# Mamba stage: the gating product gets its own step in the schedule, and the second-half output projections of the previous group run later

A Trainium2 kernel in raw Bass, reviewed for correctness before it was run.

## The reference

~~~python
import numpy as np
import jax
import jax.numpy as jnp
def _softmax(x, axis=-1):
    return jax.nn.softmax(x, axis=axis)
def _gelu(x):
    return jax.nn.gelu(x, approximate=True)
def _silu(x):
    return jax.nn.silu(x)
def _sigmoid(x):
    return jax.nn.sigmoid(x)
def _layernorm(x, axis=-1, eps=1e-05):
    m = jnp.mean(x, axis=axis, keepdims=True)
    v = jnp.var(x, axis=axis, keepdims=True)
    return (x - m) / jnp.sqrt(v + eps)
def _scatter_add(tgt, idx, src, axis=0):
    return tgt.at[idx].add(src)
def _segment_sum(src, seg, n):
    return jax.ops.segment_sum(src, seg, n)
kernel_name = 'mk_macaron_d2_jaxref_r8_ecf07e'
def setup_inputs(seed: int=0):
    np.random.seed(seed)
    _w = jnp.asarray
    def _L0_attn_setup():
        import jax, jax.numpy as jnp
        import numpy as np
        H = 32
        DN = 128
        DR = 64
        DV = 128
        DQ = DN + DR
        HID = 512
        NEG_INF = -1e+30
        key = jax.random.key(seed)
        k0, k1, k2, k3 = jax.random.split(key, 4)
        B, S = (4, 128)
        hidden_states = jax.random.normal(k0, (B, S, HID), dtype=jnp.float32)
        wq = jax.random.normal(k1, (HID, H * DQ), dtype=jnp.float32) * 0.02
        wkv = jax.random.normal(k2, (HID, H * (DN + DV) + DR), dtype=jnp.float32) * 0.02
        wo = jax.random.normal(k3, (H * DV, HID), dtype=jnp.float32) * 0.02
        return {'hidden_states': hidden_states, 'wq': wq, 'wkv': wkv, 'wo': wo}
    _L0_attn_in = _L0_attn_setup()
    def _L0_ffn_setup():
        import jax, jax.numpy as jnp
        import numpy as np
        TOP_K = 2
        key = jax.random.key(seed)
        k0, k1, k2 = jax.random.split(key, 3)
        B, S, D, H, E = (4, 256, 512, 512, 8)
        sc = 1.0 / np.sqrt(D).astype(np.float32)
        x = jax.random.normal(k0, (B, S, D), dtype=jnp.float32)
        W_gate = jax.random.normal(k1, (D, E), dtype=jnp.float32) * sc
        b_gate = jnp.zeros((E,), dtype=jnp.float32)
        W_e = jax.random.normal(k2, (E, D, H), dtype=jnp.float32) * sc
        b_e = jnp.zeros((E, H), dtype=jnp.float32)
        return {'x': x, 'W_gate': W_gate, 'b_gate': b_gate, 'W_e': W_e, 'b_e': b_e}
    _L0_ffn_in = _L0_ffn_setup()
    def _L1_attn_setup():
        import jax, jax.numpy as jnp
        import numpy as np
        from jax import lax
        H = 64
        P = 64
        N = 128
        G = 8
        K = 4
        D_MODEL = 512
        I = H * P
        GN = G * N
        CONV_DIM = I + 2 * GN
        PROJ = I + CONV_DIM + H
        EPS = 1e-05
        GROUP_SIZE = I // G
        def _reference_tuple_inner(hidden_states, in_proj_w, conv_weight, conv_bias, dt_bias, A_log, D, norm_weight, out_proj_w):
            B, L, _ = hidden_states.shape
            proj = jnp.einsum('bld,pd->blp', hidden_states, in_proj_w)
            gate = proj[..., :I]
            hbc = proj[..., I:I + CONV_DIM]
            dt = proj[..., -H:]
            pad = jnp.pad(hbc, ((0, 0), (K - 1, 0), (0, 0)))
            conv = conv_bias
            for k in range(K):
                conv = conv + pad[:, k:k + L, :] * conv_weight[:, k]
            xBC = jax.nn.silu(conv)
            x = xBC[..., :I].reshape(B, L, H, P)
            Bm = xBC[..., I:I + GN].reshape(B, L, G, N)
            Cm = xBC[..., I + GN:].reshape(B, L, G, N)
            hpg = H // G
            B_h = jnp.repeat(Bm, hpg, axis=2)
            C_h = jnp.repeat(Cm, hpg, axis=2)
            dt_p = jax.nn.softplus(dt + dt_bias)
            A = -jnp.exp(A_log)
            dA = jnp.exp(dt_p * A)
            dtx = dt_p[..., None] * x
            def step(state, inp):
                dA_t, dtx_t, B_t, C_t = inp
                state = state * dA_t[..., None, None] + dtx_t[..., None] * B_t[:, :, None, :]
                y_t = jnp.einsum('bhpn,bhn->bhp', state, C_t)
                return (state, y_t)
            xs = (jnp.moveaxis(dA, 1, 0), jnp.moveaxis(dtx, 1, 0), jnp.moveaxis(B_h, 1, 0), jnp.moveaxis(C_h, 1, 0))
            state0 = jnp.zeros((B, H, P, N), jnp.float32)
            final_state, ys = lax.scan(step, state0, xs)
            y = jnp.moveaxis(ys, 0, 1) + x * D[None, None, :, None]
            y = y.reshape(B, L, I)
            yg = y.reshape(B, L, G, GROUP_SIZE)
            var = jnp.mean(yg * yg, axis=-1, keepdims=True)
            yn = (yg * lax.rsqrt(var + EPS)).reshape(B, L, I) * norm_weight
            yn = yn * jax.nn.silu(gate)
            out = jnp.einsum('bli,di->bld', yn, out_proj_w)
            conv_state_new = jnp.moveaxis(hbc[:, L - (K - 1):, :], 1, 2)
            return (out, conv_state_new, final_state)
        key = jax.random.key(seed)
        ks = jax.random.split(key, 6)
        B, L = (2, 256)
        s = 0.02
        return {'hidden_states': jax.random.normal(ks[0], (B, L, D_MODEL), jnp.float32), 'in_proj_w': jax.random.normal(ks[1], (PROJ, D_MODEL), jnp.float32) * s, 'conv_weight': jax.random.normal(ks[2], (CONV_DIM, K), jnp.float32) * s, 'conv_bias': jnp.zeros((CONV_DIM,), jnp.float32), 'dt_bias': jnp.ones((H,), jnp.float32), 'A_log': jnp.log(jnp.arange(1, H + 1, dtype=jnp.float32)), 'D': jnp.ones((H,), jnp.float32), 'norm_weight': jnp.ones((I,), jnp.float32), 'out_proj_w': jax.random.normal(ks[3], (D_MODEL, I), jnp.float32) * s}
    _L1_attn_in = _L1_attn_setup()
    def _L1_ffn_setup():
        import jax, jax.numpy as jnp
        import numpy as np
        NUM_EXPERTS = 4
        HIDDEN = 512
        RANK = 8
        ALPHA = 8.0
        SCALE = ALPHA / RANK
        key = jax.random.key(seed)
        ks = jax.random.split(key, 6)
        B, T, H, E, R = (4, 512, HIDDEN, NUM_EXPERTS, RANK)
        x = jax.random.normal(ks[0], (B, T, H), dtype=jnp.float32)
        W_up = jax.random.normal(ks[1], (H, H), dtype=jnp.float32) / np.sqrt(H)
        gate_w = jax.random.normal(ks[2], (E, H), dtype=jnp.float32) / np.sqrt(H)
        expert_bias = jnp.zeros((E,), dtype=jnp.float32)
        lora_A = jax.random.normal(ks[3], (E, R, H), dtype=jnp.float32) / np.sqrt(H)
        lora_B = jax.random.normal(ks[4], (E, H, R), dtype=jnp.float32) * 0.01
        return {'x': x, 'W_up': W_up, 'gate_w': gate_w, 'expert_bias': expert_bias, 'lora_A': lora_A, 'lora_B': lora_B}
    _L1_ffn_in = _L1_ffn_setup()
    _d = {'L0_attn_hidden_states': _L0_attn_in['hidden_states'], 'L0_attn_wq': _L0_attn_in['wq'], 'L0_attn_wkv': _L0_attn_in['wkv'], 'L0_attn_wo': _L0_attn_in['wo'], 'L0_ffn_W_gate': _L0_ffn_in['W_gate'], 'L0_ffn_b_gate': _L0_ffn_in['b_gate'], 'L0_ffn_W_e': _L0_ffn_in['W_e'], 'L0_ffn_b_e': _L0_ffn_in['b_e'], 'L1_attn_in_proj_w': _L1_attn_in['in_proj_w'], 'L1_attn_conv_weight': _L1_attn_in['conv_weight'], 'L1_attn_conv_bias': _L1_attn_in['conv_bias'], 'L1_attn_dt_bias': _L1_attn_in['dt_bias'], 'L1_attn_A_log': _L1_attn_in['A_log'], 'L1_attn_D': _L1_attn_in['D'], 'L1_attn_norm_weight': _L1_attn_in['norm_weight'], 'L1_attn_out_proj_w': _L1_attn_in['out_proj_w'], 'L1_ffn_W_up': _L1_ffn_in['W_up'], 'L1_ffn_gate_w': _L1_ffn_in['gate_w'], 'L1_ffn_expert_bias': _L1_ffn_in['expert_bias'], 'L1_ffn_lora_A': _L1_ffn_in['lora_A'], 'L1_ffn_lora_B': _L1_ffn_in['lora_B']}
    _x0 = _d['L0_attn_hidden_states']
    _d['L0_attn_hidden_states'] = jax.random.normal(jax.random.fold_in(jax.random.key(seed), 1), (1, 1024, 512), dtype=_x0.dtype)
    del _x0
    return _d
def reference(L0_attn_hidden_states, L0_attn_wq, L0_attn_wkv, L0_attn_wo, L0_ffn_W_gate, L0_ffn_b_gate, L0_ffn_W_e, L0_ffn_b_e, L1_attn_in_proj_w, L1_attn_conv_weight, L1_attn_conv_bias, L1_attn_dt_bias, L1_attn_A_log, L1_attn_D, L1_attn_norm_weight, L1_attn_out_proj_w, L1_ffn_W_up, L1_ffn_gate_w, L1_ffn_expert_bias, L1_ffn_lora_A, L1_ffn_lora_B):
    def _L0_attn_ref(hidden_states, wq, wkv, wo):
        import jax, jax.numpy as jnp
        import numpy as np
        H = 32
        DN = 128
        DR = 64
        DV = 128
        DQ = DN + DR
        HID = 512
        NEG_INF = -1e+30
        B, S, D = hidden_states.shape
        q = jnp.einsum('bsd,de->bse', hidden_states, wq).reshape(B, S, H, DQ)
        kv = jnp.einsum('bsd,de->bse', hidden_states, wkv)
        k = kv[..., :H * DN].reshape(B, S, H, DN)
        v = kv[..., H * DN:H * (DN + DV)].reshape(B, S, H, DV)
        scale = DQ ** (-0.5)
        scores = jnp.einsum('bqhd,bkhd->bhqk', q[..., :DN], k) * scale
        causal = jnp.tril(jnp.ones((S, S), dtype=bool))
        scores = jnp.where(causal[None, None], scores, NEG_INF)
        probs = jax.nn.softmax(scores, axis=-1)
        attn = jnp.einsum('bhqk,bkhd->bqhd', probs, v).reshape(B, S, H * DV)
        return jnp.einsum('bse,ed->bsd', attn, wo)
    def _L0_ffn_ref(x, W_gate, b_gate, W_e, b_e):
        import jax, jax.numpy as jnp
        import numpy as np
        TOP_K = 2
        logits = x @ W_gate + b_gate
        _, top_idx = jax.lax.top_k(logits, TOP_K)
        y_all = jax.nn.relu(jnp.einsum('bsd,edh->bseh', x, W_e) + b_e)
        y = jnp.take_along_axis(y_all, top_idx[..., None], axis=2)
        return y.mean(axis=2)
    def _L1_attn_ref(hidden_states, in_proj_w, conv_weight, conv_bias, dt_bias, A_log, D, norm_weight, out_proj_w):
        import jax, jax.numpy as jnp
        import numpy as np
        from jax import lax
        H = 64
        P = 64
        N = 128
        G = 8
        K = 4
        D_MODEL = 512
        I = H * P
        GN = G * N
        CONV_DIM = I + 2 * GN
        PROJ = I + CONV_DIM + H
        EPS = 1e-05
        GROUP_SIZE = I // G
        def _reference_tuple_inner(hidden_states, in_proj_w, conv_weight, conv_bias, dt_bias, A_log, D, norm_weight, out_proj_w):
            B, L, _ = hidden_states.shape
            proj = jnp.einsum('bld,pd->blp', hidden_states, in_proj_w)
            gate = proj[..., :I]
            hbc = proj[..., I:I + CONV_DIM]
            dt = proj[..., -H:]
            pad = jnp.pad(hbc, ((0, 0), (K - 1, 0), (0, 0)))
            conv = conv_bias
            for k in range(K):
                conv = conv + pad[:, k:k + L, :] * conv_weight[:, k]
            xBC = jax.nn.silu(conv)
            x = xBC[..., :I].reshape(B, L, H, P)
            Bm = xBC[..., I:I + GN].reshape(B, L, G, N)
            Cm = xBC[..., I + GN:].reshape(B, L, G, N)
            hpg = H // G
            B_h = jnp.repeat(Bm, hpg, axis=2)
            C_h = jnp.repeat(Cm, hpg, axis=2)
            dt_p = jax.nn.softplus(dt + dt_bias)
            A = -jnp.exp(A_log)
            dA = jnp.exp(dt_p * A)
            dtx = dt_p[..., None] * x
            def step(state, inp):
                dA_t, dtx_t, B_t, C_t = inp
                state = state * dA_t[..., None, None] + dtx_t[..., None] * B_t[:, :, None, :]
                y_t = jnp.einsum('bhpn,bhn->bhp', state, C_t)
                return (state, y_t)
            xs = (jnp.moveaxis(dA, 1, 0), jnp.moveaxis(dtx, 1, 0), jnp.moveaxis(B_h, 1, 0), jnp.moveaxis(C_h, 1, 0))
            state0 = jnp.zeros((B, H, P, N), jnp.float32)
            final_state, ys = lax.scan(step, state0, xs)
            y = jnp.moveaxis(ys, 0, 1) + x * D[None, None, :, None]
            y = y.reshape(B, L, I)
            yg = y.reshape(B, L, G, GROUP_SIZE)
            var = jnp.mean(yg * yg, axis=-1, keepdims=True)
            yn = (yg * lax.rsqrt(var + EPS)).reshape(B, L, I) * norm_weight
            yn = yn * jax.nn.silu(gate)
            out = jnp.einsum('bli,di->bld', yn, out_proj_w)
            conv_state_new = jnp.moveaxis(hbc[:, L - (K - 1):, :], 1, 2)
            return (out, conv_state_new, final_state)
        return _reference_tuple_inner(hidden_states, in_proj_w, conv_weight, conv_bias, dt_bias, A_log, D, norm_weight, out_proj_w)[0]
    def _L1_ffn_ref(x, W_up, gate_w, expert_bias, lora_A, lora_B):
        import jax, jax.numpy as jnp
        import numpy as np
        NUM_EXPERTS = 4
        HIDDEN = 512
        RANK = 8
        ALPHA = 8.0
        SCALE = ALPHA / RANK
        B, T, H = x.shape
        E = gate_w.shape[0]
        x_flat = x.reshape(-1, H)
        logits = x_flat @ gate_w.T + expert_bias
        top1 = jnp.argmax(logits, axis=-1)
        one_hot = jax.nn.one_hot(top1, E, dtype=x_flat.dtype)
        base_out = jnp.einsum('bth,oh->bto', x, W_up)
        z = jnp.einsum('nh,erh->ner', x_flat, lora_A)
        d = jnp.einsum('ner,ehr->neh', z, lora_B) * SCALE
        delta = jnp.einsum('neh,ne->nh', d, one_hot)
        return base_out + delta.reshape(B, T, H)
    x = L0_attn_hidden_states
    x = x + 0.5 * _L0_ffn_ref(_layernorm(x, axis=-1), L0_ffn_W_gate, L0_ffn_b_gate, L0_ffn_W_e, L0_ffn_b_e)
    x = x + _L0_attn_ref(_layernorm(x, axis=-1), L0_attn_wq, L0_attn_wkv, L0_attn_wo)
    x = x + 0.5 * _L0_ffn_ref(_layernorm(x, axis=-1), L0_ffn_W_gate, L0_ffn_b_gate, L0_ffn_W_e, L0_ffn_b_e)
    x = x + 0.5 * _L1_ffn_ref(_layernorm(x, axis=-1), L1_ffn_W_up, L1_ffn_gate_w, L1_ffn_expert_bias, L1_ffn_lora_A, L1_ffn_lora_B)
    x = x + _L1_attn_ref(_layernorm(x, axis=-1), L1_attn_in_proj_w, L1_attn_conv_weight, L1_attn_conv_bias, L1_attn_dt_bias, L1_attn_A_log, L1_attn_D, L1_attn_norm_weight, L1_attn_out_proj_w)
    x = x + 0.5 * _L1_ffn_ref(_layernorm(x, axis=-1), L1_ffn_W_up, L1_ffn_gate_w, L1_ffn_expert_bias, L1_ffn_lora_A, L1_ffn_lora_B)
    return x
_drawn_inputs = setup_inputs
def setup_inputs(seed=0):
    import zlib
    import numpy as np
    out = dict(_drawn_inputs(seed))
    spreads = {'L0_ffn_b_gate': (0.0, 0.1),
     'L0_ffn_b_e': (0.0, 0.1),
     'L1_attn_conv_bias': (0.0, 0.1),
     'L1_attn_dt_bias': (1.0, 0.6),
     'L1_attn_D': (1.0, 0.2),
     'L1_attn_norm_weight': (1.0, 0.2),
     'L1_ffn_expert_bias': (0.0, 0.8)}
    factors = {'L0_attn_wq': 3.645,
     'L1_attn_A_log': 8.0,
     'L1_ffn_gate_w': 4.126,
     'L1_ffn_lora_A': 3.571,
     'L1_ffn_lora_B': 3.498}
    for name, (base, spread) in spreads.items():
        noise = np.random.default_rng([zlib.crc32(name.encode()), seed]).standard_normal(out[name].shape)
        drawn = base * np.exp(spread * noise) if base else spread * noise
        out[name] = jnp.asarray(drawn.astype(out[name].dtype))
    for name, factor in factors.items():
        out[name] = (out[name] * factor).astype(out[name].dtype)
    return out
~~~

## The kernel before

This version passed the check below.

Parts that the change does not touch are left out, as marked.

~~~python
import concourse.bass as bass
from concourse import mybir
from contextlib import ExitStack
F32 = mybir.dt.float32
F32R = mybir.dt.float32r
BF16 = mybir.dt.bfloat16
ALU = mybir.AluOpType
ACT = mybir.ActivationFunctionType
AX = mybir.AxisListType
P = 128
D = 512
S = 1024
T = S // P
C = D // P
HALF = 512
EPS = 1e-5
def build(nc, stages, hidden, wq, wkv, wo, w_gate, b_gate, w_e, b_e, in_proj_w, conv_weight, conv_bias,
          dt_bias, a_log, d_skip, norm_weight, out_proj_w, w_up, gate_w, expert_bias, lora_a, lora_b, out):
    whole = ExitStack()
    with whole:
        def sb(stack, name, shape, dtype=F32):
            return stack.enter_context(nc.sbuf_tensor(name, shape, dtype))
        def sem(stack, name):
            return stack.enter_context(nc.semaphore(name))
# ... lines 25 to 30 left out
        ps = whole.enter_context(nc.psum_tensor("ps", [P, 8, HALF], F32))
# ... lines 32 to 138 left out
        def experts_ffn(tag):
            E, K, SCALE, RING = 8, 2, 0.25, 4
# ... lines 141 to 283 left out
        def attention(tag):
            H, DN, DQ, HP = 32, 128, 192, 2
            TURNS = H // HP
            SCALE = DQ ** -0.5
            RING = 4
            with ExitStack() as st:
# ... lines 290 to 296 left out
                V = [sb(st, f"V_{part}", [P, T, HP * DN], F32R) for part in ("hi", "lo")]
                prob = sb(st, "prob", [P, 2, S])
                PT = [sb(st, f"PT_{part}", [P, T, HALF], F32R) for part in ("hi", "lo")]
# ... lines 300 to 326 left out
                N_UNITS = len(units)
# ... lines 328 to 333 left out
                for u, (hh, qt) in enumerate(units):
                    steps += beside.get(u, [])
                    if u + 2 < N_UNITS:
                        steps.append(("s", u + 2))
                    for k0 in range(0, qt + 1, 4):
                        steps.append(("t", u, k0, min(k0 + 4, qt + 1)))
                    if u + 2 < N_UNITS:
                        steps.append(("e", u + 2))
                    steps += pending
                    pending = [("ol", *pending[1][1:])] if len(pending) == 2 else []
# ... lines 344 to 347 left out
                USES = sum(s[0] in ring_kinds for s in steps)
                SPLITS = sum(s[0] in ("qk", "v", "t") for s in steps)
# ... lines 350 to 587 left out
        def lora_ffn(tag):
            E, R, SCALE = 4, 8, 1.0
            ER = E * R
            GA = E + ER
            RING = 4
            with ExitStack() as st:
# ... lines 594 to 620 left out
                SPLITS = [u for u in uses if u[0] in ("ga", "lb", "up", "z")]
# ... lines 622 to 740 left out
        def mamba(tag):
            H, PD, N, G, K = 64, 64, 128, 8, 4
            I = H * PD
            HG = H // G
            GW = HG * PD
            CT = (I + 2 * G * N) // P
            Q = S // P
            with ExitStack() as st:
# ... lines 749 to 828 left out
                        def _(act):
                            act.wait_ge(pe_step, 1)
                            act.activation(wdtT[0][:, :, :], ps[:, 0, 0:C * H].rearrange("p (c n) -> p c n", c=C), ACT.Copy)\
                               .then_inc(act_step, 1)
                            act.wait_ge(pe_step, 2)
                            act.activation(dtT[:, :].rearrange("p (h n) -> p h n", h=2), ps[0:H, 1:3, :], ACT.Copy)\
                               .then_inc(act_step, 1)
                            act.wait_ge(dve_step, 3)
                            act.activation(u[:, :], mag[:, :], ACT.Exp, scale=-1.0).then_inc(act_step, 1)
                            act.activation(rate[:, :], alog[:, :], ACT.Exp).then_inc(act_step, 1)
                            act.wait_ge(dve_step, 4)
                            act.activation(lnw[:, :], w[:, :], ACT.Ln).then_inc(act_step, 1)
                            act.wait_ge(pe_step, 4)
                            for b, dst in ((4, grown[:, :, :].rearrange(flat)), (5, through[:, :, :].rearrange(flat)), (6, dec[:, :])):
                                act.activation(dst, ps[:, b, :], ACT.Exp).then_inc(act_step, 1)
                        @block.vector
                        def _(dve):
                            dve.wait_ge(act_step, 1)
                            dve.tensor_tensor(wdtT[1][:, :, :], ps[:, 0, 0:C * H].rearrange("p (c n) -> p c n", c=C),
                                              wdtT[0][:, :, :].bitcast(F32), ALU.subtract).then_inc(dve_step, 1)
                            dve.wait_ge(pe_step, 3)
                            dve.wait_ge(loaded, 16 * 8)
                            vq = v[:, :].rearrange("p (q h) -> p q h", h=H)
                            dt_flat = dt[:, :, :].rearrange(flat)
                            n = 1
                            def then(instruction):
                                nonlocal n
                                instruction.then_inc(dve_step, 1)
                                n += 1
                                dve.wait_ge(dve_step, n)
                            then(dve.tensor_tensor(vq, ps[:, 3, :].rearrange("p (q h) -> p q h", h=H),
                                                   dt_b[:, :].unsqueeze(1).to_broadcast([P, Q, H]), ALU.add))
                            then(dve.scalar_tensor_tensor(mag[:, :], v[:, :], -1.0, v[:, :], ALU.mult, ALU.max))
                            dve.wait_ge(act_step, 4)
                            then(dve.tensor_scalar(w[:, :], u[:, :], 1.0, None, ALU.add))
                            then(dve.tensor_scalar(zero[:, :], w[:, :], 1.0, None, ALU.is_equal))
                            dve.wait_ge(act_step, 5)
                            then(dve.tensor_tensor(lnw[:, :], lnw[:, :], zero[:, :], ALU.add))
                            then(dve.tensor_tensor(lnw[:, :], lnw[:, :], u[:, :], ALU.mult))
                            then(dve.scalar_tensor_tensor(w[:, :], w[:, :], -1.0, zero[:, :], ALU.add, ALU.add))
                            then(dve.reciprocal(mag[:, :], w[:, :]))
                            then(dve.tensor_tensor(lnw[:, :], lnw[:, :], mag[:, :], ALU.mult))
                            then(dve.scalar_tensor_tensor(dt_flat, v[:, :], 0.0, lnw[:, :], ALU.max, ALU.add))
                            then(dve.scalar_tensor_tensor(a[:, :, :], dt[:, :, :], -1.0,
                                                          rate[:, :].unsqueeze(1).to_broadcast([P, Q, H]), ALU.mult, ALU.mult))
                            then(dve.tensor_scalar(a[:, :, :].rearrange(flat), a[:, :, :].rearrange(flat), -1e30, None, ALU.max))
                            then(dve.tensor_copy(a_hi[:, :, :], a[:, :, :]))
                            dve.tensor_tensor(a_lo[:, :, :], a[:, :, :], a_hi[:, :, :].bitcast(F32), ALU.subtract)
                            dve.wait_ge(consts, 2)
                            dve.tensor_copy(after_r[:, :], after[:, :])
                            dve.wait_ge(act_step, 8)
                            then(dve.tensor_tensor(to_end[:, :, :].rearrange(flat), dec[:, :], dt_flat, ALU.mult))
                NATS, NB, RING = 14, 4, 4
                nat = [sb(st, f"nat{k}", [P, D]) for k in range(NB)]
                WT = [[sb(st, f"WT{k}_{part}", [P, C, P], F32R) for part in ("hi", "lo")] for k in range(2)]
                WOT = [sb(st, f"WOT_{part}", [P, C, D], F32R) for part in ("hi", "lo")]
                gate = sb(st, "gate", [P, 4, S])
                XT = sb(st, "XT", [P, 6, S])
                raw = sb(st, "conv_raw", [P, K - 1 + S])
                acc = sb(st, "conv_acc", [P, S])
                X = sb(st, "X", [P, 2, GW])
                B = sb(st, "B", [P, 2, N])
                xdt = sb(st, "xdt", [P, GW])
                xend = sb(st, "xend", [P, GW])
                steps_a = [sb(st, f"steps_a_{part}", [P, HG, P], F32R) for part in ("hi", "lo")]
                E = sb(st, "decay", [P, 2, HG, P])
                Gm = sb(st, "Gm", [P, 2, P])
                carried = sb(st, "carried", [P, GW])
                state = sb(st, "state", [P, GW])
                yT = sb(st, "yT", [P, 4, HALF])
                var = sb(st, "m_var", [P, 4])
                rs = sb(st, "m_rs", [P, 2, 4])
                yn = [sb(st, f"yn_{part}", [P, 4, HALF], F32R) for part in ("hi", "lo")]
                def squares(j, k):
                    return XT[:, j, k * HALF:(k + 1) * HALF]
                steps = [("nat", 0), ("sa", 0), ("nat", 1), ("sq", 1)]
                for k in range(6):
                    steps.append(("proj", k, 0))
                    steps += {0: [], 1: [("ss", 1), ("yn", 1)]}.get(k, [("out", 1, k - 2)])
                    steps += [("proj", k, 1), ("nat", k + 2)]
                steps += [("proj", 6, 0), ("silu", 5), ("proj", 6, 1)]
                def prepare(c):
                    return [("xc", c), ("bc", c), ("dec", c, 0), ("dec", c, 1)] + [("sa", c + 1)] * (c + 1 < Q) + [("g", c)]
                steps += prepare(0)
                early = {0: [("nat", 8), ("proj", 7, 0)]}
                beside = {0: [("proj", 7, 1), ("nat", 9)], 1: [("proj", 8, 0)], 2: [("proj", 8, 1), ("proj", 9, 0)],
                          3: [("proj", 9, 1)], 4: [("nat", 10), ("nat", 11)], 5: [("nat", 12), ("nat", 13), ("ss", 0)],
                          6: [("out", 0, 0), ("out", 0, 1)], 7: [("out", 0, 2), ("out", 0, 3)]}
                for c in range(Q):
                    steps += early.get(c, [])
                    if c + 1 < Q:
                        steps += prepare(c + 1)
                    if c:
                        steps.append(("in", c))
                    steps += beside[c]
                    if c + 1 < Q:
                        steps.append(("st", c))
                    if c % 4 == 3:
                        steps.append(("sg", c // 4))
                    steps.append(("y", c))
                    if c == 3:
                        steps.append(("sq", 0))
                    if c == 4:
                        steps.append(("yn", 0))
                ON_PE = ("nat", "proj", "xc", "bc", "dec", "g", "in", "st", "y", "ss", "out")
                ring_of = {"proj": "a", "xc": "a", "bc": "a", "dec": "a"}
                order = {r: [s for s in steps if s[0] in ON_PE and ring_of.get(s[0], "v") == r] for r in "av"}
                at = {s: n for r in order.values() for n, s in enumerate(r)}
                def bank_of(s):
                    r = ring_of.get(s[0], "v")
                    return ps[:, (0 if r == "a" else 4) + at[s] % RING, :]
                def use_before(s):
                    n, per = at[s], len(order[ring_of.get(s[0], "v")])
                    return n - RING if n >= RING else max(m for m in range(per) if m % RING == n % RING) - per
                def yn_cols(t):
                    return [x[:, :, t * P:(t + 1) * P] for x in yn]
                full = {r: Tally(sem(st, f"full_{r}"), len(order[r])) for r in "av"}
                free = {r: Tally(sem(st, f"free_{r}"), len(order[r])) for r in "av"}
                nat_loaded = [Tally(sem(st, f"nat_loaded{k}"), len(range(k, NATS, NB)), 16) for k in range(NB)]
                nat_hi = Tally(sem(st, "nat_hi"), NATS)
                taps = Tally(sem(st, "taps"), 6 * (K - 1))
                raw_copied = Tally(sem(st, "raw_copied"), 12)
                silu_done = Tally(sem(st, "silu_done"), 6)
                steps_a_ready = Tally(sem(st, "steps_a_ready"), Q)
                x_scaled = Tally(sem(st, "x_scaled"), 2 * Q)
                mixed = Tally(sem(st, "mixed"), Q)
                state_kept = Tally(sem(st, "state_kept"), Q - 2)
                squared = Tally(sem(st, "squared"), 8)
                gate_done = Tally(sem(st, "m_gate_done"), 2)
                rs_ready = Tally(sem(st, "m_rs_ready"), 2)
                gated = Tally(sem(st, "m_gated"), 8)
                yn_hi = Tally(sem(st, "yn_hi"), 2)
                yn_lo = Tally(sem(st, "yn_lo"), 2)
                zeroed = sem(st, "m_zeroed")
                tail_full = sem(st, "m_tail_full")
                tail_var = sem(st, "m_tail_var")
                tallies = {
                    "pe": [full["a"], full["v"]],
                    "act": [free["a"], nat_hi, raw_copied, silu_done, squared, gate_done, yn_hi],
                    "dve": [free["v"], taps, mixed, state_kept, gated, yn_lo],
                    "pool": [steps_a_ready, x_scaled, rs_ready],
                }
                bc8 = [P, HG, PD]
                def heads(t):
                    return t.rearrange("p (h d) -> p h d", h=HG)
                def of_group(t, i, c):
                    return t[:, c, bass.ds(i * HG, HG)]
                def nat_dst(n):
                    if n < 10:
                        return lambda b: b.rearrange("p (c n) -> p c n", c=C), [x[:, :, :] for x in WT[n % 2]]
                    k = n - 10
                    return lambda b: b.rearrange("p (c n) -> p c n", c=C), [x[:, :, k * P:(k + 1) * P] for x in WOT]
                with nc.Block() as block:
                    @block.sync
                    def _(sp):
                        with sp.Fori(0, G) as i:
                            for n in range(NATS):
                                for m in {9: (10,), 10: ()}.get(n, (n,)):
                                    full["v"].wait(sp, i, at[("nat", m - NB)] if m >= NB else
                                                   at[("nat", [x for x in range(NATS) if x % NB == m % NB][-1])] - len(order["v"]))
                                if n < 4:
                                    src = in_proj_w[bass.ds(i * GW + (I + n * P), P), :]
                                elif n < 6:
                                    src = in_proj_w[bass.ds(i * N + (2 * I + (n - 4) * G * N), P), :]
                                elif n < 10:
                                    src = in_proj_w[bass.ds(i * GW + (n - 6) * P, P), :]
                                else:
                                    src = out_proj_w[(n - 10) * P:(n - 9) * P, bass.ds(i * GW, GW)]
                                nat_loaded[n % NB].mark(sp.dma_start(nat[n % NB][:, :], src))
                    @block.tensor
                    def _(pe):
                        for x in tallies["pe"]:
                            x.start(pe)
                        pe.wait_ge(zeroed, 2)
                        with pe.Fori(0, G) as i:
                            for s in steps:
                                kind, k = s[0], s[1]
                                if kind not in ON_PE:
                                    continue
                                r = ring_of.get(kind, "v")
                                free[r].wait(pe, i, use_before(s))
                                b = bank_of(s)
                                if kind == "nat":
                                    pe.wait_ge(nat_loaded[k % NB].sem, i * (nat_loaded[k % NB].per * 16) + (k // NB + 1) * 16)
                                    for c in range(C):
                                        last = pe.transpose(b[:, c * P:(c + 1) * P], nat[k % NB][:, c * P:(c + 1) * P],
                                                            ident[:, :])
                                elif kind == "proj":
                                    free["v"].wait(pe, i, at[("nat", k)])
                                    for c in range(C):
                                        last = mm3(pe, b, [x[:, c, :] for x in WT[k % 2]],
# ... lines 1020 to 1047 left out
                                elif kind == "y":
# ... lines 1049 to 1052 left out
                                    for j in range(4):
# ... lines 1054 to 1059 left out
                                        if k:
                                            last = pe.matmul(cols, carried[:, j * P:(j + 1) * P], ident[:, :],
                                                             start=False, stop=True, skip_group_check=True)
                                elif kind == "ss":
                                    squared.wait(pe, i, 4 * (1 - k) + 3)
                                    for t in range(4):
# ... lines 1066 to 1089 left out
                    def _(act):
# ... lines 1091 to 1093 left out
                        with act.Fori(0, G) as i:
                            for s in steps:
                                kind, k = s[0], s[1]
                                b = bank_of(s) if s in at else None
                                if kind in ring_of:
                                    full["a"].wait(act, i, at[s])
                                if kind == "nat":
                                    full["v"].wait(act, i, at[s])
                                    if k < 10:
                                        if k >= 2:
                                            full["a"].wait(act, i, at[("proj", k - 2, 1)])
                                    elif k == 10:
                                        full["v"].wait(act, i, at[("out", 1, 3)])
                                    src, dst = nat_dst(k)
                                    nat_hi.mark(act.activation(dst[0], src(b), ACT.Copy))
                                elif kind == "proj" and k >= 6:
                                    yn_lo.wait(act, i, 0)
                                    free["a"].mark(act.activation(gate[:, k - 6, s[2] * HALF:(s[2] + 1) * HALF], b, ACT.Copy))
                                elif kind == "sg":
                                    half = gate[:, :, k * HALF:(k + 1) * HALF]
                                    free["a"].wait(act, i, at[("proj", 9, 1)])
                                    gate_done.mark(act.activation(half, half, ACT.Silu))
                                elif kind == "proj":
                                    j, h = k, s[2]
                                    ct = i * 4 + j if j < 4 else i + (I // P + (j - 4) * G)
# ... lines 1119 to 1126 left out
                                    if h == 1 and j < 5:
                                        taps.wait(act, i, (K - 1) * (j + 1) - 1)
                                        if j == 0:
                                            full["v"].wait(act, i, at[("ss", 1)])
                                        silu_done.mark(act.activation(XT[:, j, :], acc[:, :], ACT.Silu))
                                elif kind == "silu":
                                    taps.wait(act, i, (K - 1) * (k + 1) - 1)
                                    silu_done.mark(act.activation(XT[:, k, :], acc[:, :], ACT.Silu))
# ... lines 1135 to 1141 left out
                                elif kind == "dec":
                                    if k >= 2 and s[2] == 0:
                                        full["v"].wait(act, i, at[("y", k - 2)])
                                    free["a"].mark(act.activation(
                                        E[:, k % 2, 4 * s[2]:4 * s[2] + 4, :].rearrange("p h t -> p (h t)"), b, ACT.Exp))
                                elif kind == "sq":
                                    free["v"].wait(act, i, at[("y", 3)] if k == 0 else at[("y", Q - 1)] - len(order["v"]))
                                    for j in range(4):
                                        squared.mark(act.activation(squares(j, k), yT[:, j, :], ACT.Square))
                                elif kind == "yn":
                                    gated.wait(act, i, 4 * (1 - k) + 3)
                                    full["v"].wait(act, i, at[("out", 1, 3)] if k == 0 else at[("out", 0, 3)] - len(order["v"]))
                                    yn_hi.mark(act.activation(yn[0][:, :, :], gate[:, :, k * HALF:(k + 1) * HALF], ACT.Copy))
                        free["v"].wait(act, G, -1)
                        for j in range(4):
                            squared.mark(act.activation(squares(j, 1), yT[:, j, :], ACT.Square))
                        gated.wait(act, G, 3)
                        yn_hi.mark(act.activation(yn[0][:, :, :], gate[:, :, HALF:S], ACT.Copy))
                    @block.gpsimd
                    def _(pool):
# ... lines 1162 to 1164 left out
                        with pool.Fori(0, G) as i:
                            for s in steps:
                                kind, k = s[0], s[1]
                                if kind == "sa":
                                    full["a"].wait(pool, i, at[("dec", k - 1, 1)] if k else
                                                   at[("dec", Q - 1, 1)] - len(order["a"]))
# ... lines 1171 to 1175 left out
                                elif kind == "g":
                                    c = k
                                    free["a"].wait(pool, i, at[("xc", c)])
                                    if c:
                                        full["v"].wait(pool, i, at[("y", c - 1)])
                                    else:
                                        full["v"].wait(pool, i, at[("y", Q - 1)] - len(order["v"]))
                                    x_scaled.mark(pool.tensor_tensor(heads(xend[:, :]), heads(X[:, c % 2, :]),
                                                                     of_group(to_end, i, c).unsqueeze(2).to_broadcast(bc8), ALU.mult))
                                    x_scaled.mark(pool.tensor_tensor(heads(xdt[:, :]), heads(X[:, c % 2, :]),
                                                                     of_group(dt, i, c).unsqueeze(2).to_broadcast(bc8), ALU.mult))
                                elif kind == "ss":
                                    free["v"].wait(pool, i, at[s])
                                    rs_ready.mark(pool.tensor_tensor(rs[:, k, :], var[:, :], minus_half[:, :].to_broadcast([P, 4]),
                                                                     ALU.pow))
                        pool.wait_ge(tail_var, 1)
                        rs_ready.mark(pool.tensor_tensor(rs[:, 1, :], var[:, :], minus_half[:, :].to_broadcast([P, 4]), ALU.pow))
                    @block.vector
                    def _(dve):
                        for x in tallies["dve"]:
                            x.start(dve)
                        for m in (yT[:, :, :], gate[:, :, HALF:S], WOT[0][:, :, :].bitcast(F32), WOT[1][:, :, :].bitcast(F32)):
                            last = dve.memset(m, 0.0)
                        last.then_inc(zeroed, 1)
                        dve.wait_ge(zeroed, 2)
                        with dve.Fori(0, G) as i:
                            for s in steps:
                                kind, k = s[0], s[1]
                                b = bank_of(s) if s in at else None
                                if kind in ON_PE and kind not in ring_of and kind != "nat":
                                    full["v"].wait(dve, i, at[s])
                                if kind == "nat":
                                    nat_hi.wait(dve, i, k)
                                    src, dst = nat_dst(k)
                                    free["v"].mark(dve.tensor_tensor(dst[1], src(b), dst[0].bitcast(F32), ALU.subtract))
                                elif kind == "proj" and k < 6 and s[2] == 1:
                                    j = k
                                    ct = i * 4 + j if j < 4 else i + (I // P + (j - 4) * G)
                                    free["a"].wait(dve, i, at[s])
                                    for m in range(K - 1):
                                        if m:
                                            taps.wait(dve, i, (K - 1) * j + m - 1)
                                        taps.mark(dve.scalar_tensor_tensor(
                                            acc[:, :], raw[:, m:m + S], conv_w[:, bass.ds(ct, 1), m], acc[:, :],
                                            ALU.mult, ALU.add))
                                elif kind == "g":
                                    free["v"].mark(dve.tensor_tensor(Gm[:, k % 2, :], b[:, 0:P], upto[:, :], ALU.mult))
                                    free["v"].wait(dve, i, at[s])
                                    free["a"].wait(dve, i, at[("dec", k, 1)])
                                    mixed.mark(dve.tensor_tensor(E[:, k % 2, :, :], E[:, k % 2, :, :],
                                                                 Gm[:, k % 2, :].unsqueeze(1).to_broadcast([P, HG, P]), ALU.mult))
                                elif kind == "in":
                                    if k >= 2:
                                        full["v"].wait(dve, i, at[("y", k - 1)])
                                    free["v"].mark(dve.tensor_tensor(heads(carried[:, :]), heads(b),
                                                                     of_group(grown, i, k).unsqueeze(2).to_broadcast(bc8), ALU.mult))
                                elif kind == "st":
                                    if k == 0:
                                        free["v"].mark(dve.tensor_copy(state[:, :], b))
                                    else:
                                        state_kept.mark(dve.tensor_tensor(heads(state[:, :]), heads(state[:, :]),
                                                                          of_group(through, i, k).unsqueeze(2).to_broadcast(bc8), ALU.mult))
                                        state_kept.wait(dve, i, k - 1)
                                        free["v"].mark(dve.tensor_tensor(state[:, :], state[:, :], b, ALU.add))
                                elif kind == "y":
                                    c = k
                                    if c % 4 == 0:
                                        squared.wait(dve, i, c + 3)
                                    for j in range(4):
                                        o = (c % 4) * P
                                        ins = dve.scalar_tensor_tensor(yT[:, j, o:o + P], XT[:, j, c * P:(c + 1) * P],
                                                                       d_col[:, bass.ds(i * 4 + j, 1)], b[:, j * P:(j + 1) * P],
                                                                       ALU.mult, ALU.add)
                                    free["v"].mark(ins)
                                elif kind == "ss":
                                    rs_ready.wait(dve, i, -k)
                                    free["v"].mark(dve.tensor_scalar(var[:, :], b[:, 0:4], EPS, None, ALU.add))
                                elif kind == "sq":
                                    gate_done.wait(dve, i, -k)
                                    free["v"].wait(dve, i, at[("y", 3)] if k == 0 else at[("y", Q - 1)] - len(order["v"]))
                                    for j in range(4):
                                        half = gate[:, j, k * HALF:(k + 1) * HALF]
                                        gated.mark(dve.scalar_tensor_tensor(half, yT[:, j, :], nw_col[:, bass.ds(i * 4 + (j + 4 * (1 - k)), 1)],
                                                                            half, ALU.mult, ALU.mult))
                                elif kind == "yn":
                                    yn_hi.wait(dve, i, 1 - k)
                                    yn_lo.mark(dve.tensor_tensor(yn[1][:, :, :], gate[:, :, k * HALF:(k + 1) * HALF],
                                                                 yn[0][:, :, :].bitcast(F32), ALU.subtract))
                                elif kind == "out":
                                    t = 4 * k + s[2]
                                    if s[2] == 0:
                                        rs_ready.wait(dve, i, 1 - k)
                                    free["v"].mark(dve.scalar_tensor_tensor(x_res[:, t, :], b, rs[:, k, s[2]:s[2] + 1],
                                                                            x_res[:, t, :], ALU.mult, ALU.add))
                        gate_done.wait(dve, G, -1)
                        free["v"].wait(dve, G, -1)
                        for j in range(4):
                            half = gate[:, j, HALF:S]
                            gated.mark(dve.scalar_tensor_tensor(half, yT[:, j, :], nw_col[:, G * 4 + j:G * 4 + j + 1],
                                                                half, ALU.mult, ALU.mult))
                        yn_hi.wait(dve, G, 0)
                        yn_lo.mark(dve.tensor_tensor(yn[1][:, :, :], gate[:, :, HALF:S], yn[0][:, :, :].bitcast(F32), ALU.subtract))
                        dve.wait_ge(tail_full, 1)
                        dve.tensor_scalar(var[:, :], ps[:, 4, 0:4], EPS, None, ALU.add).then_inc(tail_var, 1)
                        rs_ready.wait(dve, G, 0)
                        for t in range(4):
                            dve.wait_ge(tail_full, t + 2)
                            dve.scalar_tensor_tensor(x_res[:, 4 + t, :], ps[:, t, :], rs[:, 1, t:t + 1], x_res[:, 4 + t, :],
                                                     ALU.mult, ALU.add)
        steps = [("f0a", experts_ffn), ("at0", attention), ("f0b", experts_ffn),
                 ("f1a", lora_ffn), ("ssm", mamba), ("f1b", lora_ffn)]
        for tag, stage in [steps[n] for n in stages]:
            layer_norm(tag)
            stage(tag)
        with ExitStack() as st:
            stored = sem(st, "out_stored")
            with nc.Block() as block:
                @block.sync
                def _(sp):
                    sp.dma_start(out.rearrange("a (t p) d -> p (a t) d", p=P), x_res[:, :, :]).then_inc(stored, 16)
                    sp.wait_ge(stored, 16)
_INS = ['L0_attn_hidden_states', 'L0_attn_wq', 'L0_attn_wkv', 'L0_attn_wo', 'L0_ffn_W_gate', 'L0_ffn_b_gate',
        'L0_ffn_W_e', 'L0_ffn_b_e', 'L1_attn_in_proj_w', 'L1_attn_conv_weight', 'L1_attn_conv_bias',
        'L1_attn_dt_bias', 'L1_attn_A_log', 'L1_attn_D', 'L1_attn_norm_weight', 'L1_attn_out_proj_w',
        'L1_ffn_W_up', 'L1_ffn_gate_w', 'L1_ffn_expert_bias', 'L1_ffn_lora_A', 'L1_ffn_lora_B']
_STAGES = range(6)
def kernel(**inputs):
    import numpy as _np
    import concourse.bacc as _bacc
    from concourse import mybir as _mybir
    from concourse.bass_utils import run_bass_kernel_spmd as _run
    nc = _bacc.Bacc("TRN2", target_bir_lowering=False, num_devices=1)
    arrays, args = {}, []
    for name in _INS:
        a = _np.ascontiguousarray(inputs[name])
        arrays[f"in_{name}_dram"] = a
        args.append(nc.dram_tensor(f"in_{name}_dram", a.shape, _mybir.dt.from_np(a.dtype), kind="ExternalInput").ap())
    out = nc.dram_tensor("out_0_dram", (1, S, D), _mybir.dt.float32, kind="ExternalOutput").ap()
    build(nc, _STAGES, *args, out)
    r = _run(nc, [arrays], core_ids=[0])
    return r.results[0]["out_0_dram"]
~~~

## The change

The mamba stage carries the second half of each group into the next trip and interleaves it with that trip's projections. The change separates the VectorE gating product from the ScalarE squares. It becomes its own step, `("gated", k)`, which for the first half runs just before `("y", 4)`, so that VectorE no longer stalls on the Silu of the gate. The four `("out", 1, t)` projections each move one projection block later, so that the gated operand is ready when TensorE reaches them. The per-trip counts of all steps stay as they were.

~~~diff
--- before.py
+++ after.py
@@ -900,14 +900,14 @@
                 rs = sb(st, "m_rs", [P, 2, 4])
                 yn = [sb(st, f"yn_{part}", [P, 4, HALF], F32R) for part in ("hi", "lo")]
                 def squares(j, k):
                     return XT[:, j, k * HALF:(k + 1) * HALF]
-                steps = [("nat", 0), ("sa", 0), ("nat", 1), ("sq", 1)]
+                steps = [("nat", 0), ("sa", 0), ("nat", 1), ("sq", 1), ("gated", 1)]
                 for k in range(6):
                     steps.append(("proj", k, 0))
-                    steps += {0: [], 1: [("ss", 1), ("yn", 1)]}.get(k, [("out", 1, k - 2)])
+                    steps += {0: [], 1: [("ss", 1), ("yn", 1)], 2: []}.get(k, [("out", 1, k - 3)])
                     steps += [("proj", k, 1), ("nat", k + 2)]
-                steps += [("proj", 6, 0), ("silu", 5), ("proj", 6, 1)]
+                steps += [("proj", 6, 0), ("silu", 5), ("out", 1, 3), ("proj", 6, 1)]
                 def prepare(c):
                     return [("xc", c), ("bc", c), ("dec", c, 0), ("dec", c, 1)] + [("sa", c + 1)] * (c + 1 < Q) + [("g", c)]
                 steps += prepare(0)
                 early = {0: [("nat", 8), ("proj", 7, 0)]}
@@ -924,8 +924,10 @@
                     if c + 1 < Q:
                         steps.append(("st", c))
                     if c % 4 == 3:
                         steps.append(("sg", c // 4))
+                    if c == 4:
+                        steps.append(("gated", 0))
                     steps.append(("y", c))
                     if c == 3:
                         steps.append(("sq", 0))
                     if c == 4:
@@ -1249,9 +1251,9 @@
                                     free["v"].mark(ins)
                                 elif kind == "ss":
                                     rs_ready.wait(dve, i, -k)
                                     free["v"].mark(dve.tensor_scalar(var[:, :], b[:, 0:4], EPS, None, ALU.add))
-                                elif kind == "sq":
+                                elif kind == "gated":
                                     gate_done.wait(dve, i, -k)
                                     free["v"].wait(dve, i, at[("y", 3)] if k == 0 else at[("y", Q - 1)] - len(order["v"]))
                                     for j in range(4):
                                         half = gate[:, j, k * HALF:(k + 1) * HALF]
~~~

## The check

The check is the build for the chip, then a run in the instruction-level simulator with its race detector on. The run must end, and the outputs must be finite and agree with the reference within bounds. The ways it can end:

A. it passes
B. a data race: two accesses to the same memory (SBUF, PSUM or DRAM) that nothing orders, a PSUM bank conflict among them
C. a semaphore race: a wait that different increments can meet, or an increment or clear that is not ordered with a wait and can change what the wait sees
D. deadlock or hang: instructions wait on each other for ever, whether the build finds the cycle, the simulator stops, or the run times out
E. NaN or inf turns up in an output or on the way
F. wrong values: finite, but they differ from the reference by more than the check allows
G. a read of memory that was never written or still holds another tile's data, or an access out of bounds
H. the build refuses the kernel: no space, an operand or instruction that the hardware rules do not allow, or a check of the builder such as low-precision accumulation
I. the chip stops the program with an error

## The review, before the run

**Step lists and counts.** `"gated"` is not in `ON_PE`, so it gets no PSUM bank and `b` is None. Only VectorE has a branch for it in the code shown, and ScalarE keeps its own `"sq"` branch. Per trip there are still 4+4 marks on `gated`, with `gated 1` first and `gated 0` second. ScalarE's `gated.wait(act, i, 4 * (1 - k) + 3)` therefore still means 3 for half 1 and 7 for half 0. `squared` is unchanged.

**Ring "v".** The old order was nat0, nat1, nat2, ss1, nat3, out10, nat4, out11, nat5, out12, nat6, out13, nat7, g0. The new order is nat0, nat1, nat2, ss1, nat3, nat4, out10, nat5, out11, nat6, out12, nat7, out13, g0. The length is the same, and the first four entries and the tail of the trip are unchanged. Banks and waits come from `at` and `use_before`. VectorE marks `free["v"]` once per entry in the same list order, so the counts stay aligned. The tail banks are not affected.

**Later `out(1, t)`.**
- `WOT` is overwritten by nat10, and ScalarE waits `full["v"]` at `("out", 1, 3)` first. nat10 is in `beside[4]`, far later.
- `yn[0]` is overwritten at `yn 0`, which carries the same wait. `yn[1]` follows through `yn_hi`.
- `rs[:, 1, :]` is rewritten by GpSimd only after the next trip's `ss 1` mark on VectorE, which comes after all four outs.
- `XT[:, 0, :]` is rewritten by Silu after `ss 1`, which has not moved. No out reads it.
- `gate` is rewritten at proj 6 after `yn_lo.wait(act, i, 0)`. The outs read `yn`, not `gate`.

**Weights.** nat k+2 is still appended after `("proj", k, 1)`, so `WT[n % 2]` reuse is as before. The SP waits use nat indices and follow the new `at`.

**Deadlock.** `out(1, 3)` sits after `("silu", 5)`. ScalarE waits there for taps 17, which VectorE issues before nat7 and `out(1, 3)`. TensorE's `out(1, 3)` needs only out11's bank back and `yn`.

At `yn 0` ScalarE waits for gated 7. VectorE reaches it after g5, in4, nat10, nat11 and st4. The ScalarE work those need (dec 5 and nat_hi up to nat11) precedes `yn 0` in ScalarE's own order. `gate_done.wait(dve, i, 0)` is met by `sg 0` in c=3, which depends on proj(9,1). No cycle.

**yT.** This is the place that deserves the least trust. `gated 0` reads `yT[:, j, :]`. The next VectorE instructions are `y 4`, which write `yT[:, j, 0:P]`.

The read-after-write side keeps its wait on `("y", 3)`. The ScalarE squares are covered by `squared.wait(dve, i, c + 3)`, index 7.

The write-after-read between the two VectorE steps now has no semaphore. Before, TensorE's `y 4` waited four ring uses back, on in4, which VectorE marks after the old gating. That closed a loop through TensorE. Now gating comes after st4, so in4 says nothing about it.

What remains is program order on one engine. The Trainium skill's PSUM page calls the VectorE queue strict FIFO. The stale cases that its VectorE page measures are reads after writes, not writes after reads. A later write should not overtake an earlier instruction's reads, but a detector that demanded a semaphore here would report it.

**gate half 0.** Projections 6–9 and `sg 0` write it before `gate_done` 0. After gating, ScalarE reads it following gated 7, and VectorE reads it in `yn 0` following `yn_hi`. Safe.

**First trip and tail.** The zeroed `yT`, `gate` half 1 and `WOT` still make the trip-0 outs add zero. The tail waits are not touched.

**Numerics and build.** The arithmetic on each element and the operand shapes are the same, and no buffer is added. The order of additions into each `x_res[:, t, :]` over trips is unchanged.

Chances: A 0.74, B 0.16, C 0.01, D 0.03, E 0.01, F 0.03, G 0.01, H 0.005, I 0.005.

Forecast: A

## The result

The version failed with a data race.

~~~text
RaceCondition: Single-core race (core 0)
WRITE(yT) without proper synchronization with prior op READ(yT) which is DVE instruction #2136, but this WRITE is only synchronized with DVE instructions through #2134.
Prior Instruction I-6962 : DVE TensorScalarPtr out=[dt.float32@gate_set:[[4096, 128], [1, 512]]] in=[dt.float32@yT_set:[[2048, 128], [1, 512]], dt.float32@nw_col_set:R[DVE_tmp_6967][[36, 128], [1, 1]], dt.float32@gate_set:[[4096, 128], [1, 512]]] op0=AluOpType.mult reverse0=False op1=AluOpType.mult reverse1=False apply_transpose=False is_tensor_scalar_addr=False is_scalar_tensor_tensor=True is_tensor_tensor_scan=False negate_second_output=False  update:S[m_gated]++1
Current Instruction I-6996 : DVE TensorScalarPtr wait:S[squared]>=R[DVE_tmp_6993] out=[dt.float32@yT_set:[[2048, 128], [1, 128]]] in=[dt.float32@XT_set+512:[[6144, 128], [1, 128]], dt.float32@d_col_set:R[DVE_tmp_6799][[32, 128], [1, 1]], dt.float32@ps_set+2048:[[4096, 128], [1, 128]]] op0=AluOpType.mult reverse0=False op1=AluOpType.add reverse1=False apply_transpose=False is_tensor_scalar_addr=False is_scalar_tensor_tensor=True is_tensor_tensor_scan=False negate_second_output=False 
~~~

## The repair

A later version passed the same check. Against the failing version:

~~~diff
--- before.py
+++ after.py
@@ -1237,18 +1237,19 @@
                                     else:
                                         state_kept.mark(dve.tensor_tensor(heads(state[:, :]), heads(state[:, :]),
                                                                           of_group(through, i, k).unsqueeze(2).to_broadcast(bc8), ALU.mult))
                                         state_kept.wait(dve, i, k - 1)
                                         free["v"].mark(dve.tensor_tensor(state[:, :], state[:, :], b, ALU.add))
                                 elif kind == "y":
                                     c = k
                                     if c % 4 == 0:
                                         squared.wait(dve, i, c + 3)
+                                        gated.wait(dve, i, c + 3)
                                     for j in range(4):
                                         o = (c % 4) * P
                                         ins = dve.scalar_tensor_tensor(yT[:, j, o:o + P], XT[:, j, c * P:(c + 1) * P],
                                                                        d_col[:, bass.ds(i * 4 + j, 1)], b[:, j * P:(j + 1) * P],
                                                                        ALU.mult, ALU.add)
                                     free["v"].mark(ins)
                                 elif kind == "ss":
                                     rs_ready.wait(dve, i, -k)
                                     free["v"].mark(dve.tensor_scalar(var[:, :], b[:, 0:4], EPS, None, ALU.add))
~~~

## Why

The tool reports a write to `yT` that nothing orders after a read of `yT`, both on VectorE.

**The two instructions.** The prior one, I-6962, reads `yT` at offset 0 for 512 columns and writes `gate` at offset 0, with `update:S[m_gated]++1`. That is `gated.mark(dve.scalar_tensor_tensor(half, yT[:, j, :], ...` with j = 0 and k = 0.

The current one, I-6996, writes 128 columns at `yT` offset 0 and reads `XT_set+512` and `ps_set+2048`. Column 512 of `XT[:, 0, :]` is c = 4. Offset 2048 at 512 per bank is bank 4. In the new "v" order `("y", 4)` is entry 36 and 36 % 4 = 0, so its bank is 4 + 0. This is `y 4`, j = 0.

**Before the change.** The gating stood in VectorE's `"sq"` branch, right after `("y", 3)`. VectorE then ran g5, in4, nat10, nat11 and st4 before `y 4`. Several waits in that stretch covered the gating:
- g5 waits for its own mark (`free["v"].wait(dve, i, at[s])`).
- st4 waits for its own multiply (`state_kept.wait(dve, i, k - 1)`).
- TensorE's `y 4` waits for `use_before`, entry 32, which is in4.

**After the change.** `("gated", 0)` is appended between `("st", 4)` and `("y", 4)`, so everything that those waits observe now comes before the gating. `y 4` itself waits on two things.
- `full["v"]`: the ring wait behind it reaches only in4.
- `squared.wait(dve, i, c + 3)`: this covers ScalarE's squares, whose own wait is on `y 3`.

Neither observes `m_gated`. The message says the write is synchronised through #2134 while the read is #2136. If only datapath instructions are numbered, st4's multiply is #2134, its add #2135 and the first gating #2136. That fits `state_kept.wait` as the last wait that counted.

**The repair.** `gated.wait(dve, i, c + 3)` is added before the writes.
- At c = 4 it waits for mark 7, the fourth mark of `gated 0`. It therefore covers j = 0 to 3, not only the reported pair.
- At c = 0 it waits for mark 3, the last of `gated 1`. Waits such as g0's already lie between those two, so that half is not what cured the fault.

The wait adds a real order on completion, so it cures the missing edge rather than hiding it. It adds no cycle. The marks that it waits for precede it in VectorE's own order, so they are issued before the wait is reached.

**No part in the fault.** The `out` steps moved one block later, the moved `("out", 1, 3)`, and `("gated", 1)` at the head of the trip.

**Not settled.** The definition of the tallies and TensorE's waits at `y` are left out above. The message does not give the loop trip.

## On a chip

The run shows only the detector's objection; no wrong value was reported. The Trainium skill's VectorE page measures stale data for same-engine reads after writes and says one intervening VectorE instruction removes it. Here each `y 4` write follows its conflicting read with three VectorE instructions between, so harm on a chip looks unlikely, but nothing shown measures a write after a read between two VectorE instructions.

## The review in hindsight

The review named the cause exactly and then chose A. It wrote that the write-after-read "now has no semaphore", that "in4 says nothing about it", and that "a detector that demanded a semaphore here would report it".

The step that went wrong is "What remains is program order on one engine", closed with strict FIFO and "A later write should not overtake an earlier instruction's reads". That argues about the chip. The check includes a race detector, and nothing in the code showed that it takes program order as an ordering between two VectorE instructions.

The code gave a hint the other way, though no proof, since the own-engine waits named here guard reads after writes. VectorE waits on its own marks at `state_kept.wait(dve, i, k - 1)`, `taps.wait(dve, i, (K - 1) * j + m - 1)` and `free["v"].wait(dve, i, at[s])`. The passing version gave no support either, because the review itself found that its read and write were joined by semaphores. A dependence that loses its last semaphore edge leaves no closed suspicion, so B deserved the larger share.

A smaller flaw is that the old cover was described only as a loop through TensorE. The own-engine waits in g5 and st4 covered it too.

## What to carry to other kernels

When a step moves later in one engine's list, list every wait that lay between it and the next conflicting access, and check whether any that still comes after the moved step observes that step or a later one on its engine. Here the `full["v"]` and `squared` waits still came after it and observed neither. Cover that came from unrelated waits, such as a ring slot or another buffer's own-engine wait, can disappear silently. In this run the detector also demanded a semaphore path for a write after a read on the same engine. FIFO issue did not satisfy it, and a wait on the moved step's own completion counter did.
